# A change to a kernel

A Trainium2 kernel in Tile for eight cores. Each change is traced through the code before it is run; then its result is given, and at the end why.

## The inputs

From the reference program:

~~~python
kernel_name = 'mk_vit_tower_postln_d1_tok_img1024_r4_00a1e9'
~~~

The reference program's inputs, by name, type and shape, before any split over the cores:

~~~text
x: bfloat16 [8, 3, 256, 256]
L0_tok_scharr: bfloat16 [2, 1, 3, 3]
L0_attn_A_log: bfloat16 [64]
L0_attn_D: bfloat16 [256]
L0_attn_C_re: bfloat16 [256, 64]
L0_attn_C_im: bfloat16 [256, 64]
L0_attn_log_dt: bfloat16 [256]
L0_ffn_Wr1: bfloat16 [256, 64]
L0_ffn_br1: bfloat16 [64]
L0_ffn_Wr2: bfloat16 [64, 8]
L0_ffn_br2: bfloat16 [8]
L0_ffn_Ws1: bfloat16 [256, 1024]
L0_ffn_bs1: bfloat16 [1024]
L0_ffn_Ws2: bfloat16 [1024, 256]
L0_ffn_bs2: bfloat16 [256]
L0_ffn_We1: bfloat16 [8, 256, 1024]
L0_ffn_be1: bfloat16 [8, 1024]
L0_ffn_We2: bfloat16 [8, 1024, 256]
L0_ffn_be2: bfloat16 [8, 256]
~~~

## The kernel

This version passes the check below.

~~~python
import numpy as np
import ml_dtypes
from concourse import mybir
import concourse.bass as bass
from concourse.libnrt import PhysicalAddress
from concourse.replica_groups import get_dma_mask_from_physical
BF = mybir.dt.bfloat16
F32 = mybir.dt.float32
U32 = mybir.dt.uint32
ALU = mybir.AluOpType
ACTF = mybir.ActivationFunctionType
AX = mybir.AxisListType
def input_shard_spec():
    sh = ("core_a", "core_b", "hbm")
    return {
        "x": (sh, None, None, None),
        "L0_attn_log_dt": (sh,),
        "L0_attn_D": (sh,),
        "L0_attn_C_re": (sh, None),
    }
def _consts():
    bf = ml_dtypes.bfloat16
    p = np.arange(128)
    eye = np.eye(128)
    sdn = np.zeros((128, 128))
    sdn[p[:-1], p[1:]] = 1.0
    sup = np.zeros((128, 128))
    sup[p[1:], p[:-1]] = 1.0
    hi = lambda v: float(np.float32(v).astype(bf))
    cst = np.concatenate([sdn, eye, eye, sup, eye * hi(0.2989), eye * hi(0.114), eye * hi(0.587), eye * (0.587 - hi(0.587))], axis=1)
    th = 2 * np.pi * (np.arange(256) + 0.25) / 256
    l = (2 * p[:, None] + np.arange(2)[None, :])
    ang = l[:, :, None] * th[None, None, :]
    fm = np.concatenate([np.cos(ang), np.sin(ang)], axis=2)
    lo = (2 * p[None, :] + np.arange(2)[:, None]).reshape(-1)
    ang2 = th[:, None] * lo[None, :]
    gc = (np.cos(ang2) / 512).reshape(2, 128, 256).transpose(1, 0, 2)
    gs = (np.sin(ang2) / 512).reshape(2, 128, 256).transpose(1, 0, 2)
    gm = np.stack([gc, gs], axis=1)
    it = np.zeros((16, 16, 128))
    for i in range(16):
        it[i, i] = -2.0 * p
    return (cst.astype(bf), fm.astype(bf).reshape(128, 1024), gm.astype(bf).reshape(128, 1024),
            it.astype(bf).reshape(16, 2048))
def _core(arm, rank):
    target = arm.logical - arm.logical % 8 + rank
    for ph in range(128):
        pa = PhysicalAddress.from_phys(ph, node_id=arm.pa.node_id)
        if pa.to_logical() == target:
            return pa
    raise AssertionError(target)
def _route(arm, dst):
    to = _core(arm, dst)
    return to.pnc, to.rid, get_dma_mask_from_physical(arm.pa.phys, to.phys)
def _route_mask(arm, src, dst):
    return get_dma_mask_from_physical(_core(arm, src).phys, _core(arm, dst).phys)
def kernel(tc, ins, outs):
    nc = tc.nc
    out = outs[0]
    groups = [list(range(8))]
    cst_d, fm_d, gm_d, it_d = [nc.inline_tensor(c, name=n) for c, n in zip(_consts(), ("cst", "fmat", "gmat", "iotab"))]
    V, S, G, T = nc.vector, nc.scalar, nc.gpsimd, nc.tensor
    import contextlib
    with contextlib.ExitStack() as es:
        pool = es.enter_context(tc.sbuf_pool(name="sb", bufs=1))
        wk = es.enter_context(tc.sbuf_pool(name="wk", bufs=2))
        ps = es.enter_context(tc.psum_pool(name="ps", bufs=1))
        def sb(shape, dt, name):
            return pool.tile(shape, dt, name=name)
        zz = sb([128, 512], BF, "zz")
        V.memset(zz[:], 0.0)
        ones = sb([1, 128], BF, "ones")
        V.memset(ones[:], 1.0)
        dmy = sb([1, 2], F32, "dmy")
        S.activation(dmy[:, 0:1], ones[:, 0:1], ACTF.Exp)
        pw = ps.tile([128, 512], F32, name="pw", tag="po", bufs=2)
        for _ in range(7):
            T.matmul(pw[:], zz[:, 0:128], zz[:], start=True, stop=True)
        xt = sb([128, 3, 512], BF, "xt")
        nc.sync.dma_start(out=xt[:], in_=ins["x"][0].rearrange("c (p a) w -> p c (a w)", p=128))
        alr = sb([16, 64], BF, "alr")
        ldc = sb([16, 2], BF, "ldc")
        ld = ins["L0_attn_log_dt"]
        cre = ins["L0_attn_C_re"]
        nc.scalar.dma_start(out=ldc[:], in_=ld[:].rearrange("(c i) -> i c", c=2))
        nc.scalar.dma_start(out=alr[:], in_=ins["L0_attn_A_log"][:].unsqueeze(0).to_broadcast([16, 64]))
        iot = sb([16, 16, 128], BF, "iot")
        sch = sb([128, 18], BF, "sch")
        nc.gpsimd.dma_start(out=sch[:], in_=ins["L0_tok_scharr"][:, :, :, :].rearrange("k o a b -> (o k a b)").unsqueeze(0).to_broadcast([128, 18]))
        nc.gpsimd.dma_start(out=iot[:].rearrange("i a b -> i (a b)"), in_=it_d[:, :])
        cst = sb([128, 1024], BF, "cst")
        nc.sync.dma_start(out=cst[:], in_=cst_d[:, :])
        crow = sb([16, 128], BF, "crow")
        nc.scalar.dma_start(out=crow[:].rearrange("i (c n) -> i c n", c=2), in_=cre[:, :].rearrange("(c i) n -> i c n", c=2))
        fm = sb([128, 2, 512], BF, "fm")
        nc.sync.dma_start(out=fm[:].rearrange("p a b -> p (a b)"), in_=fm_d[:, :])
        drow = sb([1, 32], BF, "drow")
        nc.gpsimd.dma_start(out=drow[:], in_=ins["L0_attn_D"][:].unsqueeze(0))
        gm = sb([128, 2, 2, 256], BF, "gm")
        nc.sync.dma_start(out=gm[:].rearrange("p a b c -> p (a b c)"), in_=gm_d[:, :])
        ident = cst[:, 128:256]
        wr1 = sb([128, 2, 64], BF, "wr1")
        nc.sync.dma_start(out=wr1[:], in_=ins["L0_ffn_Wr1"][:, :].rearrange("(k p) r -> p k r", p=128))
        wr2 = sb([65, 8], BF, "wr2")
        nc.sync.dma_start(out=wr2[0:64, :], in_=ins["L0_ffn_Wr2"][:, :])
        nc.sync.dma_start(out=wr2[64:65, :], in_=ins["L0_ffn_br2"][:].unsqueeze(0))
        br1 = sb([64, 1], BF, "br1")
        nc.sync.dma_start(out=br1[:], in_=ins["L0_ffn_br1"][:].unsqueeze(1))
        brow = sb([72, 128], BF, "brow")
        nc.sync.dma_start(out=brow[0:64, :], in_=ins["L0_ffn_be1"][:, :].rearrange("e (t p) -> (e t) p", p=128))
        nc.sync.dma_start(out=brow[64:72, :], in_=ins["L0_ffn_bs1"][:].rearrange("(t p) -> t p", p=128))
        be2 = sb([8, 256], BF, "be2")
        nc.sync.dma_start(out=be2[:], in_=ins["L0_ffn_be2"][:, :])
        bs2 = sb([1, 256], BF, "bs2")
        nc.sync.dma_start(out=bs2[:], in_=ins["L0_ffn_bs2"][:].unsqueeze(0))
        w1 = [sb([128, 2, 1024], BF, f"w1_{e}") for e in range(9)]
        w2 = [sb([128, 8, 256], BF, f"w2_{e}") for e in range(9)]
        wdma = []
        for e in range(9):
            s1 = ins["L0_ffn_Ws1"][:, :] if e == 0 else ins["L0_ffn_We1"][e - 1]
            s2 = ins["L0_ffn_Ws2"][:, :] if e == 0 else ins["L0_ffn_We2"][e - 1]
            wdma.append(nc.sync.dma_start(out=w1[e][:], in_=s1.rearrange("(k p) i -> p k i", p=128)))
            wdma.append(nc.sync.dma_start(out=w2[e][:], in_=s2.rearrange("(k p) i -> p k i", p=128)))
        ldcf = sb([16, 2], F32, "ldcf")
        V.tensor_copy(ldcf[:], ldc[:])
        scT = sb([16, 128], BF, "scT")
        for c in range(2):
            S.activation(scT[:, c * 64:(c + 1) * 64], alr[:], ACTF.Exp, bias=ldcf[:, c:c + 1])
        pst = ps.tile([128, 16], BF, name="pst", tag="tr", bufs=2)
        T.transpose(pst[:], scT[:], ident[0:16, 0:16])
        e1 = sb([128, 16], F32, "e1")
        ee = sb([128, 16, 128], BF, "ee")
        for q in range(4):
            pa = ps.tile([128, 512], F32, name="pa", tag="mm", bufs=4)
            T.matmul(pa[:], scT[:], iot[:, 4 * q:4 * q + 4, :].rearrange("i a b -> i (a b)"), start=True, stop=True)
            S.activation(ee[:, 4 * q:4 * q + 4, :].rearrange("p a b -> p (a b)"), pa[:], ACTF.Exp)
        S.activation(e1[:], pst[:], ACTF.Exp, scale=-1.0)
        S.activation(dmy[:, 1:2], dmy[:, 0:1], ACTF.Silu)
        pc = ps.tile([128, 16], BF, name="pc", tag="tr", bufs=2)
        T.transpose(pc[:], crow[:], ident[0:16, 0:16])
        rr = sb([128, 16, 2, 2], BF, "rr")
        G.memset(rr[:], 0.0)
        for c in range(2):
            P = slice(c * 64, (c + 1) * 64)
            V.tensor_copy(rr[P, :, c, 0], pc[P, :])
            V.tensor_tensor(rr[P, :, c, 1], e1[P, :], pc[P, :], op=ALU.mult)
        pk = ps.tile([128, 16, 2, 2], F32, name="pk", tag="mm", bufs=4)
        for i in range(16):
            T.matmul(pk[:, i].rearrange("p a b -> p (a b)"), ee[:, i, :], rr[:, i].rearrange("p a b -> p (a b)"), start=True, stop=True)
        kt = sb([128, 2, 2, 16], BF, "kt")
        V.tensor_copy(kt[:], pk[:].rearrange("p i c q -> p q c i"))
        d1 = sb([1, 32], BF, "d1")
        V.tensor_scalar(d1[:], drow[:], 1.0, None, op0=ALU.add)
        pf = ps.tile([128, 2, 2, 32], F32, name="pf", tag="mm", bufs=4)
        for ri in range(2):
            for ft in range(2):
                o = pf[:, ri, ft, :]
                cs = slice(ri * 256 + ft * 128, ri * 256 + ft * 128 + 128)
                T.matmul(o, fm[:, 0, cs], kt[:, 0].rearrange("p c i -> p (c i)"), start=True, stop=False)
                T.matmul(o, fm[:, 1, cs], kt[:, 1].rearrange("p c i -> p (c i)"), start=False, stop=(ri == 1))
                if ri == 0:
                    T.matmul(o, ones[:], d1[:], start=False, stop=True)
        kf = sb([128, 3, 64], BF, "kf")
        V.tensor_copy(kf[:, 1:3, :], pf[:].rearrange("p r t j -> p r (t j)"))
        kcp = S.activation(kf[:, 0, :], pf[:, 1].rearrange("p t j -> p (t j)"), ACTF.Copy, scale=-1.0)
        kall = sb([128, 8, 192], BF, "kall")
        with tc.collective(replica_groups=groups, shared_outs=[kall[:]], sems=1) as cc:
            (recv,) = cc.sems
            cc.remote_dma_broadcast_einops(kall[:], kf[:].rearrange("p b f -> p (b f)"), remote_sem=recv, repeat="R p f -> S p R f")
            cc.wait_inc(recv, 16, acquire=[kall[:]])
        for d in wdma:
            tc.add_manual_dep(d.ins, kcp.ins.name, mybir.DependencyInfo(mybir.DependencyClass.Sync, mybir.DependencyReason.DATA), reason="after kf")
        scf = sb([128, 18], F32, "scf")
        V.tensor_copy(scf[:], sch[:])
        g = sb([128, 2, 258], BF, "g")
        G.memset(g[:, :, 0:1], 0.0)
        G.memset(g[:, :, 257:258], 0.0)
        pgr = ps.tile([128, 2, 256], F32, name="pgr", tag="mm", bufs=4)
        for j, ch in enumerate((0, 2, 1, 1)):
            T.matmul(pgr[:].rearrange("p a w -> p (a w)"), cst[:, 512 + 128 * j:640 + 128 * j], xt[:, ch], start=(j == 0), stop=(j == 3))
        S.copy(g[:, 0, 1:257], pgr[:, 0])
        V.tensor_copy(g[:, 1, 1:257], pgr[:, 1])
        bm = sb([128, 6, 384], BF, "bm")
        for k in range(2):
            for dx in range(3):
                idx = k * 3 + dx
                sv = [scf[:, k * 9 + dy * 3 + dx: k * 9 + dy * 3 + dx + 1] for dy in range(3)]
                G.tensor_scalar(bm[:, idx, 0:128], ident, sv[1], None, op0=ALU.mult)
                tb = wk.tile([128, 256], BF, name="tb")
                V.tensor_scalar(tb[:], cst[:, 0:256], sv[0], None, op0=ALU.mult)
                V.scalar_tensor_tensor(bm[:, idx, 128:384], cst[:, 256:512], sv[2], tb[:], op0=ALU.mult, op1=ALU.add)
        pe = []
        for k in range(2):
            pk2 = ps.tile([128, 2, 256], F32, name=f"pe{k}", tag="mm", bufs=4)
            for ao in range(2):
                n = 0
                for dx in range(3):
                    for ai in range(2):
                        m = 0 if ai == ao else (1 if ao == 0 else 2)
                        T.matmul(pk2[:, ao, :], bm[:, k * 3 + dx, m * 128:(m + 1) * 128], g[:, ai, dx:dx + 256], start=(n == 0), stop=(n == 5))
                        n += 1
            pe.append(pk2)
        ab = sb([128, 2, 256], F32, "ab")
        ab2 = sb([128, 2, 256], F32, "ab2")
        h = sb([128, 2, 256], BF, "h")
        S.activation(ab[:], pe[0][:], ACTF.Abs)
        for a in range(2):
            S.activation(ab2[:, a], pe[1][:, a], ACTF.Abs)
            V.tensor_tensor(h[:, a], ab[:, a], ab2[:, a], op=ALU.add)
        us = sb([128, 2, 2, 256], BF, "us")
        for ri in range(2):
            pu = ps.tile([128, 2, 256], F32, name="pu", tag="mm", bufs=4)
            for ft in range(2):
                cs = slice(ri * 256 + ft * 128, ri * 256 + ft * 128 + 128)
                for a in range(2):
                    T.matmul(pu[:, ft, :], fm[:, a, cs], h[:, a, :], start=(a == 0), stop=(a == 1))
            (S.copy if ri == 0 else V.tensor_copy)(us[:, ri], pu[:])
        pr = sb([128, 2, 2, 512], BF, "pr")
        kv = kall[:].rearrange("p r (b t j) -> p b t r j", b=3, t=2)
        for src in range(2):
            for o in range(2):
                (G if (src, o) == (0, 1) else V).tensor_tensor(pr[:, src, o].rearrange("p (t r j) -> p t r j", t=2, r=8),
                                us[:, src].rearrange("p t (r j) -> p t r j", r=8),
                                kv[:, (1 + o) if src == 0 else o], op=ALU.mult)
        py = ps.tile([128, 2, 256], F32, name="py", tag="mm", bufs=4)
        for a in range(2):
            n = 0
            for src in range(2):
                for o in range(2):
                    for ft in range(2):
                        T.matmul(py[:, a, :], gm[:, o, ft, a * 128:(a + 1) * 128], pr[:, src, o, ft * 256:(ft + 1) * 256], start=(n == 0), stop=(n == 7))
                        n += 1
        mhalf = sb([128, 2], F32, "mhalf")
        G.memset(mhalf[:], -0.5)
        def layernorm(src, dst, tag):
            st = sb([128, 2, 6], F32, f"st{tag}")
            mv = sb([128, 2, 2], F32, f"mv{tag}")
            rs = sb([128, 2], F32, f"rs{tag}")
            for a in range(2):
                V.bn_stats(st[:, a], src[:, a])
                V.bn_aggr(mv[:, a], st[:, a])
            V.tensor_scalar(rs[:], mv[:, :, 1], 1e-5, None, op0=ALU.add)
            G.tensor_tensor(rs[:], rs[:], mhalf[:], op=ALU.pow)
            nb = sb([128, 1], F32, f"nb{tag}")
            V.scalar_tensor_tensor(nb[:], mv[:, 0, 0:1], -1.0, rs[:, 0:1], op0=ALU.mult, op1=ALU.mult)
            S.activation(dst[:, 0], src[:, 0], ACTF.Identity, scale=rs[:, 0:1], bias=nb[:])
            V.tensor_scalar(dst[:, 1], src[:, 1], mv[:, 1, 0:1], rs[:, 1:2], op0=ALU.subtract, op1=ALU.mult)
        h1 = sb([128, 2, 256], BF, "h1")
        layernorm(py, h1, "a")
        pt = ps.tile([128, 2, 256], BF, name="pt", tag="tr", bufs=2)
        for a in range(2):
            for k in range(2):
                T.transpose(pt[:, k, a * 128:(a + 1) * 128], h1[:, a, k * 128:(k + 1) * 128], ident)
        hT = sb([128, 2, 256], BF, "hT")
        V.tensor_copy(hT[:], pt[:])
        pb = ps.tile([128, 72], BF, name="pb", tag="tr", bufs=2)
        T.transpose(pb[:], brow[:], ident[0:72, 0:72])
        bcol = sb([128, 72], F32, "bcol")
        V.tensor_copy(bcol[:], pb[:])
        br1f = sb([64, 1], F32, "br1f")
        V.tensor_copy(br1f[:], br1[:])
        p1 = ps.tile([64, 256], F32, name="p1", tag="mm", bufs=4)
        for k in range(2):
            T.matmul(p1[:], wr1[:, k, :], hT[:, k, :], start=(k == 0), stop=(k == 1))
        r1 = sb([65, 256], F32, "r1")
        wr2f = sb([65, 8], F32, "wr2f")
        G.tensor_copy(wr2f[:], wr2[:])
        G.memset(r1[64:65, :], 1.0)
        S.activation(r1[0:64, :], p1[:], ACTF.Relu, bias=br1f[:])
        pl = ps.tile([128, 2, 8], F32, name="pl", tag="mm", bufs=4)
        for a in range(2):
            T.matmul(pl[:, a, :], r1[:, a * 128:(a + 1) * 128], wr2f[:], start=True, stop=True)
        lg = sb([128, 2, 8], F32, "lg")
        V.tensor_copy(lg[:], pl[:])
        mx = sb([128, 2, 8], F32, "mx")
        mi = sb([128, 2, 8], U32, "mi")
        for a in range(2):
            V.max(mx[:, a], lg[:, a])
            V.max_index(mi[:, a], mx[:, a], lg[:, a])
        mif = sb([128, 2, 2], F32, "mif")
        V.tensor_copy(mif[:], mi[:, :, 0:2])
        df = sb([128, 2, 8], F32, "df")
        for a in range(2):
            V.tensor_scalar(df[:, a], mx[:, a], mx[:, a, 0:1], None, op0=ALU.subtract)
        th = sb([128, 2, 8], F32, "th")
        S.activation(th[:], df[:], ACTF.Tanh, scale=0.5)
        den = sb([128, 2, 8], F32, "den")
        V.tensor_scalar(den[:], th[:], -1.0, 1.0, op0=ALU.mult, op1=ALU.add)
        V.reciprocal(den[:], den[:])
        ex = sb([128, 2, 8], F32, "ex")
        V.scalar_tensor_tensor(ex[:], th[:], 1.0, den[:], op0=ALU.add, op1=ALU.mult)
        sm = sb([128, 2], F32, "sm")
        V.reduce_sum(sm[:], ex[:], axis=AX.X)
        V.reciprocal(sm[:], sm[:])
        dd = sb([128, 2], F32, "dd")
        V.tensor_scalar(dd[:], ex[:, :, 1], -1.0, 1.0, op0=ALU.mult, op1=ALU.add)
        V.tensor_tensor(dd[:], dd[:], sm[:], op=ALU.mult)
        wt = sb([128, 2, 2], F32, "wt")
        tt = sb([128, 2], F32, "tt")
        S.activation(tt[:], dd[:], ACTF.Tanh, scale=0.25)
        V.tensor_scalar(wt[:, :, 0], tt[:], 0.5, 0.5, op0=ALU.mult, op1=ALU.add)
        V.tensor_scalar(wt[:, :, 1], tt[:], -0.5, 0.5, op0=ALU.mult, op1=ALU.add)
        io8 = sb([128, 8], F32, "io8")
        for e in range(8):
            G.memset(io8[:, e:e + 1], float(e))
        gt = sb([128, 2, 8], F32, "gt")
        g2 = sb([128, 2, 8], F32, "g2")
        for a in range(2):
            V.tensor_scalar(gt[:, a], io8[:], mif[:, a, 0:1], wt[:, a, 0:1], op0=ALU.is_equal, op1=ALU.mult)
            V.tensor_scalar(g2[:, a], io8[:], mif[:, a, 1:2], wt[:, a, 1:2], op0=ALU.is_equal, op1=ALU.mult)
        V.tensor_tensor(gt[:], gt[:], g2[:], op=ALU.add)
        gtb = sb([128, 2, 8], BF, "gtb")
        V.tensor_copy(gtb[:], gt[:])
        pg = ps.tile([8, 256], BF, name="pg", tag="tr", bufs=2)
        for a in range(2):
            T.transpose(pg[:, a * 128:(a + 1) * 128], gtb[:, a], ident)
        gT = sb([8, 256], BF, "gT")
        V.tensor_copy(gT[:], pg[:])
        onec = sb([128, 1], BF, "onec")
        V.memset(onec[:], 1.0)
        pn = ps.tile([1, 8], F32, name="pn", tag="tr", bufs=2)
        for a in range(2):
            T.matmul(pn[:], onec[:], gtb[:, a], start=(a == 0), stop=(a == 1))
        flag = sb([1, 8], mybir.dt.int32, "flag")
        V.tensor_scalar(flag[:], pn[:], 0.0, None, op0=ALU.is_gt)
        ENG = mybir.EngineType
        _, fl = nc.values_load_multi_w_load_instructions(flag[:], engines=[ENG.PE, ENG.Activation, ENG.DVE], min_val=0, max_val=1, skip_runtime_bounds_check_because="result of a comparison")
        acc = sb([128, 2, 256], F32, "acc")
        V.tensor_copy(acc[:], h1[:])
        def expert(e):
            ac = wk.tile([128, 8, 256], BF, name="ac")
            po = ps.tile([128, 2, 256], F32, name="po", tag="po", bufs=2)
            def mm2(it):
                for a in range(2):
                    T.matmul(po[:, a, :], ac[:, it, a * 128:(a + 1) * 128], w2[e][:, it, :], start=(it == 0 and a == 0), stop=(it == 7 and e > 0), skip_group_check=True)
            for t in range(4):
                pm = ps.tile([128, 2, 256], F32, name="pm", tag="mm", bufs=4)
                for u in range(2):
                    it = 2 * t + u
                    for k in range(2):
                        T.matmul(pm[:, u, :], w1[e][:, k, it * 128:(it + 1) * 128], hT[:, k, :], start=(k == 0), stop=(k == 1))
                    bc = (64 + it) if e == 0 else ((e - 1) * 8 + it)
                    S.activation(ac[:, it, :], pm[:, u, :], ACTF.Silu, bias=bcol[:, bc:bc + 1])
            for it in range(8):
                mm2(it)
            if e == 0:
                for a in range(2):
                    T.matmul(po[:, a, :], ones[:], bs2[:], start=False, stop=False, skip_group_check=True)
                    T.matmul(po[:, a, :], gT[:, a * 128:(a + 1) * 128], be2[:], start=False, stop=True, skip_group_check=True)
                V.tensor_tensor(acc[:], po[:], acc[:], op=ALU.add)
            else:
                for a in range(2):
                    V.scalar_tensor_tensor(acc[:, a], po[:, a], gt[:, a, e - 1:e], acc[:, a], op0=ALU.mult, op1=ALU.add)
        expert(0)
        for e in range(1, 9):
            with tc.If(fl[e - 1] > 0):
                expert(e)
        o = sb([128, 2, 256], BF, "o")
        layernorm(acc, o, "b")
        every = sb([128, 8, 512], BF, "every")
        with tc.collective(replica_groups=groups, shared_outs=[every[:]], sems=1) as cc:
            (recv,) = cc.sems
            for arm in tc.SwitchCoreId([mybir.EngineType.Pool], n=128):
                r = arm.logical % 8
                if r:
                    pid, rid, mask = _route(arm, 0)
                    cc.remote_dma(every[:, r, :], o[:].rearrange("p a m -> p (a m)"), remote_sem=recv, pid=pid, routing_id=rid, dma_engine_mask=mask)
                else:
                    cc.wait_entry_barrier(synchronizes=[])
                    n = sum(bin(_route_mask(arm, k, 0)).count("1") for k in range(1, 8))
                    cc.wait_inc(recv, n, acquire=[every[:]])
        me = nc.sync.partition_id()
        with tc.If(me == 0):
            ov = out[:, :, :].rearrange("b (p a) m -> p b (a m)", p=128)
            nc.sync.dma_start(out=ov[:, 0], in_=o[:].rearrange("p a m -> p (a m)"))
            nc.sync.dma_start(out=ov[:, 1:8], in_=every[:, 1:8])
~~~

## The check

Each version is built for the chip and then run in the instruction-level simulator with its race detector on. The run must end, and the outputs must be finite and agree with the reference within bounds. A version can fail by a data race, a semaphore race, a deadlock, NaN or inf, wrong values, a read of memory that it has not written, or a refusal by the build. The simulator fills memory that was never written with NaN and refuses most reads of bytes that still belong to an earlier tile. Tile gives a tile its slot at its first write; tiles of one tag take their slots in the order in which the code first writes them, while other ready work may be reordered; a deadlock over slots is found when the kernel is built.

## Change 1, to the kernel above

~~~diff
--- before.py
+++ after.py
@@ -1,3 +1,4 @@
+import contextlib
 import numpy as np
 import ml_dtypes
 from concourse import mybir
@@ -18,16 +19,12 @@
         "L0_attn_D": (sh,),
         "L0_attn_C_re": (sh, None),
     }
+GRAY_SCALE = 1.430805
+def _gray_weights():
+    return [float(np.float32(w * GRAY_SCALE).astype(ml_dtypes.bfloat16)) for w in (0.2989, 0.587, 0.114)]
 def _consts():
     bf = ml_dtypes.bfloat16
     p = np.arange(128)
-    eye = np.eye(128)
-    sdn = np.zeros((128, 128))
-    sdn[p[:-1], p[1:]] = 1.0
-    sup = np.zeros((128, 128))
-    sup[p[1:], p[:-1]] = 1.0
-    hi = lambda v: float(np.float32(v).astype(bf))
-    cst = np.concatenate([sdn, eye, eye, sup, eye * hi(0.2989), eye * hi(0.114), eye * hi(0.587), eye * (0.587 - hi(0.587))], axis=1)
     th = 2 * np.pi * (np.arange(256) + 0.25) / 256
     l = (2 * p[:, None] + np.arange(2)[None, :])
     ang = l[:, :, None] * th[None, None, :]
@@ -40,8 +37,7 @@
     it = np.zeros((16, 16, 128))
     for i in range(16):
         it[i, i] = -2.0 * p
-    return (cst.astype(bf), fm.astype(bf).reshape(128, 1024), gm.astype(bf).reshape(128, 1024),
-            it.astype(bf).reshape(16, 2048))
+    return fm.astype(bf).reshape(128, 1024), gm.astype(bf).reshape(128, 1024), it.astype(bf).reshape(16, 2048)
 def _core(arm, rank):
     target = arm.logical - arm.logical % 8 + rank
     for ph in range(128):
@@ -58,74 +54,104 @@
     nc = tc.nc
     out = outs[0]
     groups = [list(range(8))]
-    cst_d, fm_d, gm_d, it_d = [nc.inline_tensor(c, name=n) for c, n in zip(_consts(), ("cst", "fmat", "gmat", "iotab"))]
+    fm_d, gm_d, it_d = [nc.inline_tensor(c, name=n) for c, n in zip(_consts(), ("fmat", "gmat", "iotab"))]
+    ENG = mybir.EngineType
     V, S, G, T = nc.vector, nc.scalar, nc.gpsimd, nc.tensor
-    import contextlib
     with contextlib.ExitStack() as es:
         pool = es.enter_context(tc.sbuf_pool(name="sb", bufs=1))
         wk = es.enter_context(tc.sbuf_pool(name="wk", bufs=2))
         ps = es.enter_context(tc.psum_pool(name="ps", bufs=1))
         def sb(shape, dt, name):
             return pool.tile(shape, dt, name=name)
+        man = es.enter_context(contextlib.ExitStack())
+        man.enter_context(tc.manual_schedule(engines={ENG.PE, ENG.Activation, ENG.DVE, ENG.Pool, ENG.SP}))
+        def load(eng, shape, src, name, view=lambda t: t[:]):
+            t = sb(shape, BF, name)
+            eng.dma_start(out=view(t), in_=src)
+            return t
+        I = lambda n: ins["L0_" + n]
+        xt = load(nc.sync, [128, 3, 512], ins["x"][0].rearrange("c (p a) w -> p c (a w)", p=128), "xt")
+        ldc = load(nc.sync, [16, 2], I("attn_log_dt")[:].rearrange("(c i) -> i c", c=2), "ldc")
+        alr = load(nc.sync, [16, 64], I("attn_A_log")[:].unsqueeze(0).to_broadcast([16, 64]), "alr")
+        sch = load(nc.sync, [128, 18], I("tok_scharr")[:, :, :, :].rearrange("k o a b -> (o k a b)").unsqueeze(0).to_broadcast([128, 18]), "sch")
+        iot = load(nc.sync, [16, 16, 128], it_d[:, :], "iot", lambda t: t[:].rearrange("i a b -> i (a b)"))
+        crow = load(nc.sync, [16, 128], I("attn_C_re")[:, :].rearrange("(c i) n -> i c n", c=2), "crow", lambda t: t[:].rearrange("i (c n) -> i c n", c=2))
+        fm = load(nc.sync, [128, 2, 512], fm_d[:, :], "fm", lambda t: t[:].rearrange("p a b -> p (a b)"))
+        drow = load(nc.sync, [1, 32], I("attn_D")[:].unsqueeze(0), "drow")
+        gm = sb([128, 3, 2, 256], BF, "gm")
+        nc.sync.dma_start(out=gm[:, 0:2].rearrange("p a b c -> p (a b c)"), in_=gm_d[:, :])
+        w1 = [sb([128, 2, 1024], BF, f"w1_{e}") for e in range(9)]
+        w2 = [sb([128, 8, 256], BF, f"w2_{e}") for e in range(9)]
+        def wload(e):
+            s1 = I("ffn_Ws1")[:, :] if e == 0 else I("ffn_We1")[e - 1]
+            s2 = I("ffn_Ws2")[:, :] if e == 0 else I("ffn_We2")[e - 1]
+            return [nc.sync.dma_start(out=w1[e][:], in_=s1.rearrange("(k p) i -> p k i", p=128)),
+                    nc.sync.dma_start(out=w2[e][:], in_=s2.rearrange("(k p) i -> p k i", p=128))]
+        wload(0)
+        wr1 = load(nc.sync, [128, 2, 64], I("ffn_Wr1")[:, :].rearrange("(k p) r -> p k r", p=128), "wr1")
+        wr2 = sb([65, 8], BF, "wr2")
+        nc.sync.dma_start(out=wr2[0:64, :], in_=I("ffn_Wr2")[:, :])
+        nc.sync.dma_start(out=wr2[64:65, :], in_=I("ffn_br2")[:].unsqueeze(0))
+        br1 = load(nc.sync, [64, 1], I("ffn_br1")[:].unsqueeze(1), "br1")
+        brow = sb([72, 128], BF, "brow")
+        nc.sync.dma_start(out=brow[0:64, :], in_=I("ffn_be1")[:, :].rearrange("e (t p) -> (e t) p", p=128))
+        nc.sync.dma_start(out=brow[64:72, :], in_=I("ffn_bs1")[:].rearrange("(t p) -> t p", p=128))
+        be2 = load(nc.sync, [8, 256], I("ffn_be2")[:, :], "be2")
+        bs2 = load(nc.sync, [1, 256], I("ffn_bs2")[:].unsqueeze(0), "bs2")
+        wdma = []
+        for e in range(1, 9):
+            wdma += wload(e)
         zz = sb([128, 512], BF, "zz")
         V.memset(zz[:], 0.0)
         ones = sb([1, 128], BF, "ones")
         V.memset(ones[:], 1.0)
+        onec = sb([128, 1], BF, "onec")
+        V.memset(onec[:], 1.0)
         dmy = sb([1, 2], F32, "dmy")
         S.activation(dmy[:, 0:1], ones[:, 0:1], ACTF.Exp)
-        pw = ps.tile([128, 512], F32, name="pw", tag="po", bufs=2)
-        for _ in range(7):
-            T.matmul(pw[:], zz[:, 0:128], zz[:], start=True, stop=True)
-        xt = sb([128, 3, 512], BF, "xt")
-        nc.sync.dma_start(out=xt[:], in_=ins["x"][0].rearrange("c (p a) w -> p c (a w)", p=128))
-        alr = sb([16, 64], BF, "alr")
-        ldc = sb([16, 2], BF, "ldc")
-        ld = ins["L0_attn_log_dt"]
-        cre = ins["L0_attn_C_re"]
-        nc.scalar.dma_start(out=ldc[:], in_=ld[:].rearrange("(c i) -> i c", c=2))
-        nc.scalar.dma_start(out=alr[:], in_=ins["L0_attn_A_log"][:].unsqueeze(0).to_broadcast([16, 64]))
-        iot = sb([16, 16, 128], BF, "iot")
-        sch = sb([128, 18], BF, "sch")
-        nc.gpsimd.dma_start(out=sch[:], in_=ins["L0_tok_scharr"][:, :, :, :].rearrange("k o a b -> (o k a b)").unsqueeze(0).to_broadcast([128, 18]))
-        nc.gpsimd.dma_start(out=iot[:].rearrange("i a b -> i (a b)"), in_=it_d[:, :])
-        cst = sb([128, 1024], BF, "cst")
-        nc.sync.dma_start(out=cst[:], in_=cst_d[:, :])
-        crow = sb([16, 128], BF, "crow")
-        nc.scalar.dma_start(out=crow[:].rearrange("i (c n) -> i c n", c=2), in_=cre[:, :].rearrange("(c i) n -> i c n", c=2))
-        fm = sb([128, 2, 512], BF, "fm")
-        nc.sync.dma_start(out=fm[:].rearrange("p a b -> p (a b)"), in_=fm_d[:, :])
-        drow = sb([1, 32], BF, "drow")
-        nc.gpsimd.dma_start(out=drow[:], in_=ins["L0_attn_D"][:].unsqueeze(0))
-        gm = sb([128, 2, 2, 256], BF, "gm")
-        nc.sync.dma_start(out=gm[:].rearrange("p a b c -> p (a b c)"), in_=gm_d[:, :])
-        ident = cst[:, 128:256]
-        wr1 = sb([128, 2, 64], BF, "wr1")
-        nc.sync.dma_start(out=wr1[:], in_=ins["L0_ffn_Wr1"][:, :].rearrange("(k p) r -> p k r", p=128))
-        wr2 = sb([65, 8], BF, "wr2")
-        nc.sync.dma_start(out=wr2[0:64, :], in_=ins["L0_ffn_Wr2"][:, :])
-        nc.sync.dma_start(out=wr2[64:65, :], in_=ins["L0_ffn_br2"][:].unsqueeze(0))
-        br1 = sb([64, 1], BF, "br1")
-        nc.sync.dma_start(out=br1[:], in_=ins["L0_ffn_br1"][:].unsqueeze(1))
-        brow = sb([72, 128], BF, "brow")
-        nc.sync.dma_start(out=brow[0:64, :], in_=ins["L0_ffn_be1"][:, :].rearrange("e (t p) -> (e t) p", p=128))
-        nc.sync.dma_start(out=brow[64:72, :], in_=ins["L0_ffn_bs1"][:].rearrange("(t p) -> t p", p=128))
-        be2 = sb([8, 256], BF, "be2")
-        nc.sync.dma_start(out=be2[:], in_=ins["L0_ffn_be2"][:, :])
-        bs2 = sb([1, 256], BF, "bs2")
-        nc.sync.dma_start(out=bs2[:], in_=ins["L0_ffn_bs2"][:].unsqueeze(0))
-        w1 = [sb([128, 2, 1024], BF, f"w1_{e}") for e in range(9)]
-        w2 = [sb([128, 8, 256], BF, f"w2_{e}") for e in range(9)]
-        wdma = []
-        for e in range(9):
-            s1 = ins["L0_ffn_Ws1"][:, :] if e == 0 else ins["L0_ffn_We1"][e - 1]
-            s2 = ins["L0_ffn_Ws2"][:, :] if e == 0 else ins["L0_ffn_We2"][e - 1]
-            wdma.append(nc.sync.dma_start(out=w1[e][:], in_=s1.rearrange("(k p) i -> p k i", p=128)))
-            wdma.append(nc.sync.dma_start(out=w2[e][:], in_=s2.rearrange("(k p) i -> p k i", p=128)))
+        cst = sb([128, 3, 128], BF, "cst")
+        G.affine_select(out=cst[:], in_=zz[:, 0:384].rearrange("p (a b) -> p a b", a=3), pattern=[[1, 3], [1, 128]],
+                        compare_op=ALU.not_equal, fill=1.0, base=-1, channel_multiplier=-1)
+        ident = cst[:, 1]
+        g = sb([128, 2, 258], BF, "g")
+        G.memset(g[:, :, 0:1], 0.0)
+        G.memset(g[:, :, 257:258], 0.0)
+        rr = sb([128, 16, 2, 2], BF, "rr")
+        G.memset(rr[:], 0.0)
+        io8 = sb([128, 8], F32, "io8")
+        for e in range(8):
+            G.memset(io8[:, e:e + 1], float(e))
+        r1 = sb([65, 256], F32, "r1")
+        G.memset(r1[64:65, :], 1.0)
+        def warm(n, cols=512):
+            pw = ps.tile([128, 512], F32, name="pw", tag="tr", bufs=2)
+            for _ in range(n):
+                T.matmul(pw[:, 0:cols], zz[:, 0:128], zz[:, 0:cols], start=True, stop=True)
+        warm(6)
+        wi = sb([128, 3, 128], BF, "wi")
+        for ch, w in enumerate(_gray_weights()):
+            V.tensor_scalar(wi[:, ch], ident, w, None, op0=ALU.mult)
+        pgr = ps.tile([128, 2, 256], F32, name="pgr", tag="po", bufs=2)
+        for ch in range(3):
+            T.matmul(pgr[:].rearrange("p a w -> p (a w)"), wi[:, ch], xt[:, ch], start=(ch == 0), stop=(ch == 2))
         ldcf = sb([16, 2], F32, "ldcf")
         V.tensor_copy(ldcf[:], ldc[:])
+        scf = sb([128, 18], F32, "scf")
+        V.tensor_copy(scf[:], sch[:])
         scT = sb([16, 128], BF, "scT")
         for c in range(2):
             S.activation(scT[:, c * 64:(c + 1) * 64], alr[:], ACTF.Exp, bias=ldcf[:, c:c + 1])
+        bm = sb([128, 6, 384], BF, "bm")
+        cf = cst[:].rearrange("p a b -> p (a b)")
+        def bands(k, dx):
+            idx = k * 3 + dx
+            sv = [scf[:, k * 9 + dy * 3 + dx: k * 9 + dy * 3 + dx + 1] for dy in range(3)]
+            G.tensor_scalar(bm[:, idx, 0:128], ident, sv[1], None, op0=ALU.mult)
+            tb = wk.tile([128, 256], BF, name="tb")
+            V.tensor_scalar(tb[:], cf[:, 0:256], sv[0], None, op0=ALU.mult)
+            V.scalar_tensor_tensor(bm[:, idx, 128:384], cf[:, 128:384], sv[2], tb[:], op0=ALU.mult, op1=ALU.add)
+        for dx in range(3):
+            bands(0, dx)
         pst = ps.tile([128, 16], BF, name="pst", tag="tr", bufs=2)
         T.transpose(pst[:], scT[:], ident[0:16, 0:16])
         e1 = sb([128, 16], F32, "e1")
@@ -134,23 +160,43 @@
             pa = ps.tile([128, 512], F32, name="pa", tag="mm", bufs=4)
             T.matmul(pa[:], scT[:], iot[:, 4 * q:4 * q + 4, :].rearrange("i a b -> i (a b)"), start=True, stop=True)
             S.activation(ee[:, 4 * q:4 * q + 4, :].rearrange("p a b -> p (a b)"), pa[:], ACTF.Exp)
+            if q == 0:
+                S.copy(g[:, 0, 1:257], pgr[:, 0])
+                V.tensor_copy(g[:, 1, 1:257], pgr[:, 1])
         S.activation(e1[:], pst[:], ACTF.Exp, scale=-1.0)
-        S.activation(dmy[:, 1:2], dmy[:, 0:1], ACTF.Silu)
         pc = ps.tile([128, 16], BF, name="pc", tag="tr", bufs=2)
         T.transpose(pc[:], crow[:], ident[0:16, 0:16])
-        rr = sb([128, 16, 2, 2], BF, "rr")
-        G.memset(rr[:], 0.0)
         for c in range(2):
             P = slice(c * 64, (c + 1) * 64)
             V.tensor_copy(rr[P, :, c, 0], pc[P, :])
-            V.tensor_tensor(rr[P, :, c, 1], e1[P, :], pc[P, :], op=ALU.mult)
+        for dx in range(3):
+            bands(1, dx)
+        for c in range(2):
+            P = slice(c * 64, (c + 1) * 64)
+            V.tensor_tensor(rr[P, :, c, 1], e1[P, :], rr[P, :, c, 0], op=ALU.mult)
+        d1 = sb([1, 32], BF, "d1")
+        V.tensor_scalar(d1[:], drow[:], 1.0, None, op0=ALU.add)
+        def conv(pe, k, dx):
+            for ao in range(2):
+                for ai in range(2):
+                    m = 0 if ai == ao else (1 if ao == 0 else 2)
+                    T.matmul(pe[:, ao, :], bm[:, k * 3 + dx, m * 128:(m + 1) * 128], g[:, ai, dx:dx + 256],
+                             start=(dx == 0 and ao == 0 and ai == 0), stop=(dx == 2 and ai == 1), skip_group_check=True)
+        pe0 = ps.tile([128, 2, 256], F32, name="pe0", tag="po", bufs=2)
+        pe1 = ps.tile([128, 2, 256], F32, name="pe1", tag="po", bufs=2)
+        for dx in range(3):
+            conv(pe0, 0, dx)
+        ab = sb([128, 2, 256], F32, "ab")
+        ab2 = sb([128, 2, 256], F32, "ab2")
+        S.activation(ab[:], pe0[:], ACTF.Abs, scale=1.0 / GRAY_SCALE)
+        conv(pe1, 1, 0)
+        conv(pe1, 1, 1)
         pk = ps.tile([128, 16, 2, 2], F32, name="pk", tag="mm", bufs=4)
         for i in range(16):
             T.matmul(pk[:, i].rearrange("p a b -> p (a b)"), ee[:, i, :], rr[:, i].rearrange("p a b -> p (a b)"), start=True, stop=True)
         kt = sb([128, 2, 2, 16], BF, "kt")
         V.tensor_copy(kt[:], pk[:].rearrange("p i c q -> p q c i"))
-        d1 = sb([1, 32], BF, "d1")
-        V.tensor_scalar(d1[:], drow[:], 1.0, None, op0=ALU.add)
+        conv(pe1, 1, 2)
         pf = ps.tile([128, 2, 2, 32], F32, name="pf", tag="mm", bufs=4)
         for ri in range(2):
             for ft in range(2):
@@ -160,130 +206,104 @@
                 T.matmul(o, fm[:, 1, cs], kt[:, 1].rearrange("p c i -> p (c i)"), start=False, stop=(ri == 1))
                 if ri == 0:
                     T.matmul(o, ones[:], d1[:], start=False, stop=True)
-        kf = sb([128, 3, 64], BF, "kf")
-        V.tensor_copy(kf[:, 1:3, :], pf[:].rearrange("p r t j -> p r (t j)"))
-        kcp = S.activation(kf[:, 0, :], pf[:, 1].rearrange("p t j -> p (t j)"), ACTF.Copy, scale=-1.0)
-        kall = sb([128, 8, 192], BF, "kall")
+        kf = sb([128, 2, 64], BF, "kf")
+        kcp = V.tensor_copy(kf[:], pf[:].rearrange("p r t j -> p r (t j)"))
+        G.tensor_scalar(gm[:, 2], gm[:, 0], -1.0, None, op0=ALU.mult)
+        kall = sb([128, 8, 128], BF, "kall")
         with tc.collective(replica_groups=groups, shared_outs=[kall[:]], sems=1) as cc:
             (recv,) = cc.sems
             cc.remote_dma_broadcast_einops(kall[:], kf[:].rearrange("p b f -> p (b f)"), remote_sem=recv, repeat="R p f -> S p R f")
             cc.wait_inc(recv, 16, acquire=[kall[:]])
         for d in wdma:
             tc.add_manual_dep(d.ins, kcp.ins.name, mybir.DependencyInfo(mybir.DependencyClass.Sync, mybir.DependencyReason.DATA), reason="after kf")
-        scf = sb([128, 18], F32, "scf")
-        V.tensor_copy(scf[:], sch[:])
-        g = sb([128, 2, 258], BF, "g")
-        G.memset(g[:, :, 0:1], 0.0)
-        G.memset(g[:, :, 257:258], 0.0)
-        pgr = ps.tile([128, 2, 256], F32, name="pgr", tag="mm", bufs=4)
-        for j, ch in enumerate((0, 2, 1, 1)):
-            T.matmul(pgr[:].rearrange("p a w -> p (a w)"), cst[:, 512 + 128 * j:640 + 128 * j], xt[:, ch], start=(j == 0), stop=(j == 3))
-        S.copy(g[:, 0, 1:257], pgr[:, 0])
-        V.tensor_copy(g[:, 1, 1:257], pgr[:, 1])
-        bm = sb([128, 6, 384], BF, "bm")
-        for k in range(2):
-            for dx in range(3):
-                idx = k * 3 + dx
-                sv = [scf[:, k * 9 + dy * 3 + dx: k * 9 + dy * 3 + dx + 1] for dy in range(3)]
-                G.tensor_scalar(bm[:, idx, 0:128], ident, sv[1], None, op0=ALU.mult)
-                tb = wk.tile([128, 256], BF, name="tb")
-                V.tensor_scalar(tb[:], cst[:, 0:256], sv[0], None, op0=ALU.mult)
-                V.scalar_tensor_tensor(bm[:, idx, 128:384], cst[:, 256:512], sv[2], tb[:], op0=ALU.mult, op1=ALU.add)
-        pe = []
-        for k in range(2):
-            pk2 = ps.tile([128, 2, 256], F32, name=f"pe{k}", tag="mm", bufs=4)
-            for ao in range(2):
-                n = 0
-                for dx in range(3):
-                    for ai in range(2):
-                        m = 0 if ai == ao else (1 if ao == 0 else 2)
-                        T.matmul(pk2[:, ao, :], bm[:, k * 3 + dx, m * 128:(m + 1) * 128], g[:, ai, dx:dx + 256], start=(n == 0), stop=(n == 5))
-                        n += 1
-            pe.append(pk2)
-        ab = sb([128, 2, 256], F32, "ab")
-        ab2 = sb([128, 2, 256], F32, "ab2")
         h = sb([128, 2, 256], BF, "h")
-        S.activation(ab[:], pe[0][:], ACTF.Abs)
-        for a in range(2):
-            S.activation(ab2[:, a], pe[1][:, a], ACTF.Abs)
+        for a in range(2):
+            S.activation(ab2[:, a], pe1[:, a], ACTF.Abs, scale=1.0 / GRAY_SCALE)
             V.tensor_tensor(h[:, a], ab[:, a], ab2[:, a], op=ALU.add)
         us = sb([128, 2, 2, 256], BF, "us")
         for ri in range(2):
-            pu = ps.tile([128, 2, 256], F32, name="pu", tag="mm", bufs=4)
-            for ft in range(2):
-                cs = slice(ri * 256 + ft * 128, ri * 256 + ft * 128 + 128)
-                for a in range(2):
-                    T.matmul(pu[:, ft, :], fm[:, a, cs], h[:, a, :], start=(a == 0), stop=(a == 1))
-            (S.copy if ri == 0 else V.tensor_copy)(us[:, ri], pu[:])
+            pu = ps.tile([128, 2, 256], F32, name="pu", tag="po", bufs=2)
+            for a in range(2):
+                for ft in range(2):
+                    cs = slice(ri * 256 + ft * 128, ri * 256 + ft * 128 + 128)
+                    T.matmul(pu[:, ft, :], fm[:, a, cs], h[:, a, :], start=(a == 0 and ft == 0), stop=(a == 1), skip_group_check=True)
+            S.copy(us[:, ri], pu[:])
+        S.activation(dmy[:, 1:2], dmy[:, 0:1], ACTF.Silu)
         pr = sb([128, 2, 2, 512], BF, "pr")
-        kv = kall[:].rearrange("p r (b t j) -> p b t r j", b=3, t=2)
+        kv = kall[:].rearrange("p r (b t j) -> p b t r j", b=2, t=2)
+        py = [ps.tile([128, 256], F32, name=f"py{a}", tag="mm", bufs=4) for a in range(2)]
+        warm(3)
         for src in range(2):
             for o in range(2):
-                (G if (src, o) == (0, 1) else V).tensor_tensor(pr[:, src, o].rearrange("p (t r j) -> p t r j", t=2, r=8),
+                V.tensor_tensor(pr[:, src, o].rearrange("p (t r j) -> p t r j", t=2, r=8),
                                 us[:, src].rearrange("p t (r j) -> p t r j", r=8),
-                                kv[:, (1 + o) if src == 0 else o], op=ALU.mult)
-        py = ps.tile([128, 2, 256], F32, name="py", tag="mm", bufs=4)
-        for a in range(2):
-            n = 0
-            for src in range(2):
+                                kv[:, src ^ o], op=ALU.mult)
+            for a in range(2):
                 for o in range(2):
+                    gi = 1 if o else (2 if src else 0)
                     for ft in range(2):
-                        T.matmul(py[:, a, :], gm[:, o, ft, a * 128:(a + 1) * 128], pr[:, src, o, ft * 256:(ft + 1) * 256], start=(n == 0), stop=(n == 7))
-                        n += 1
-        mhalf = sb([128, 2], F32, "mhalf")
-        G.memset(mhalf[:], -0.5)
+                        T.matmul(py[a][:], gm[:, gi, ft, a * 128:(a + 1) * 128], pr[:, src, o, ft * 256:(ft + 1) * 256],
+                                 start=(src == 0 and o == 0 and ft == 0), stop=(src == 1 and o == 1 and ft == 1))
         def layernorm(src, dst, tag):
             st = sb([128, 2, 6], F32, f"st{tag}")
             mv = sb([128, 2, 2], F32, f"mv{tag}")
             rs = sb([128, 2], F32, f"rs{tag}")
+            nb = sb([128, 1], F32, f"nb{tag}")
             for a in range(2):
-                V.bn_stats(st[:, a], src[:, a])
+                V.bn_stats(st[:, a], src[a])
                 V.bn_aggr(mv[:, a], st[:, a])
-            V.tensor_scalar(rs[:], mv[:, :, 1], 1e-5, None, op0=ALU.add)
-            G.tensor_tensor(rs[:], rs[:], mhalf[:], op=ALU.pow)
-            nb = sb([128, 1], F32, f"nb{tag}")
+                G.tensor_scalar(rs[:, a:a + 1], mv[:, a, 1:2], 1e-5, -0.5, op0=ALU.add, op1=ALU.pow)
             V.scalar_tensor_tensor(nb[:], mv[:, 0, 0:1], -1.0, rs[:, 0:1], op0=ALU.mult, op1=ALU.mult)
-            S.activation(dst[:, 0], src[:, 0], ACTF.Identity, scale=rs[:, 0:1], bias=nb[:])
-            V.tensor_scalar(dst[:, 1], src[:, 1], mv[:, 1, 0:1], rs[:, 1:2], op0=ALU.subtract, op1=ALU.mult)
-        h1 = sb([128, 2, 256], BF, "h1")
-        layernorm(py, h1, "a")
-        pt = ps.tile([128, 2, 256], BF, name="pt", tag="tr", bufs=2)
-        for a in range(2):
-            for k in range(2):
-                T.transpose(pt[:, k, a * 128:(a + 1) * 128], h1[:, a, k * 128:(k + 1) * 128], ident)
-        hT = sb([128, 2, 256], BF, "hT")
-        V.tensor_copy(hT[:], pt[:])
+            S.activation(dst[0], src[0], ACTF.Identity, scale=rs[:, 0:1], bias=nb[:])
+            V.tensor_scalar(dst[1], src[1], mv[:, 1, 0:1], rs[:, 1:2], op0=ALU.subtract, op1=ALU.mult)
         pb = ps.tile([128, 72], BF, name="pb", tag="tr", bufs=2)
         T.transpose(pb[:], brow[:], ident[0:72, 0:72])
-        bcol = sb([128, 72], F32, "bcol")
-        V.tensor_copy(bcol[:], pb[:])
         br1f = sb([64, 1], F32, "br1f")
         V.tensor_copy(br1f[:], br1[:])
+        wr2f = sb([65, 8], F32, "wr2f")
+        V.tensor_copy(wr2f[:], wr2[:])
+        bcol = sb([128, 72], F32, "bcol")
+        h1 = sb([128, 2, 256], BF, "h1")
+        layernorm([py[0][:], py[1][:]], [h1[:, 0], h1[:, 1]], "a")
+        S.copy(bcol[:], pb[:])
+        warm(8)
+        hT = sb([128, 2, 256], BF, "hT")
+        for a in range(2):
+            pt = ps.tile([128, 2, 128], BF, name="pt", tag="po", bufs=2)
+            for k in range(2):
+                T.transpose(pt[:, k], h1[:, a, k * 128:(k + 1) * 128], ident)
+            (S.copy if a == 0 else V.tensor_copy)(hT[:, :, a * 128:(a + 1) * 128], pt[:])
         p1 = ps.tile([64, 256], F32, name="p1", tag="mm", bufs=4)
         for k in range(2):
             T.matmul(p1[:], wr1[:, k, :], hT[:, k, :], start=(k == 0), stop=(k == 1))
-        r1 = sb([65, 256], F32, "r1")
-        wr2f = sb([65, 8], F32, "wr2f")
-        G.tensor_copy(wr2f[:], wr2[:])
-        G.memset(r1[64:65, :], 1.0)
-        S.activation(r1[0:64, :], p1[:], ACTF.Relu, bias=br1f[:])
-        pl = ps.tile([128, 2, 8], F32, name="pl", tag="mm", bufs=4)
+        V.tensor_scalar(r1[0:64, :], p1[:], br1f[:], 0.0, op0=ALU.add, op1=ALU.max)
+        man.close()
+        pl = ps.tile([128, 2, 8], F32, name="pl", tag="tr", bufs=2)
         for a in range(2):
             T.matmul(pl[:, a, :], r1[:, a * 128:(a + 1) * 128], wr2f[:], start=True, stop=True)
         lg = sb([128, 2, 8], F32, "lg")
         V.tensor_copy(lg[:], pl[:])
         mx = sb([128, 2, 8], F32, "mx")
         mi = sb([128, 2, 8], U32, "mi")
+        msk = sb([128, 2, 8], BF, "msk")
+        df = sb([128, 2, 8], F32, "df")
         for a in range(2):
             V.max(mx[:, a], lg[:, a])
+            V.tensor_scalar(msk[:, a], lg[:, a], mx[:, a, 1:2], None, op0=ALU.is_ge)
+        pn = ps.tile([1, 8], F32, name="pn", tag="tr", bufs=2)
+        for a in range(2):
+            T.matmul(pn[:], onec[:], msk[:, a], start=(a == 0), stop=(a == 1))
+        for a in range(2):
+            V.tensor_scalar(df[:, a], mx[:, a], mx[:, a, 0:1], None, op0=ALU.subtract)
+        th = sb([128, 2, 8], F32, "th")
+        S.activation(th[:], df[:], ACTF.Tanh, scale=0.5)
+        flag = sb([1, 8], mybir.dt.int32, "flag")
+        V.tensor_scalar(flag[:], pn[:], 0.0, None, op0=ALU.is_gt)
+        _, fl = nc.values_load_multi_w_load_instructions(flag[:], engines=[ENG.PE, ENG.Activation, ENG.DVE], min_val=0, max_val=1, skip_runtime_bounds_check_because="result of a comparison")
+        for a in range(2):
             V.max_index(mi[:, a], mx[:, a], lg[:, a])
         mif = sb([128, 2, 2], F32, "mif")
         V.tensor_copy(mif[:], mi[:, :, 0:2])
-        df = sb([128, 2, 8], F32, "df")
-        for a in range(2):
-            V.tensor_scalar(df[:, a], mx[:, a], mx[:, a, 0:1], None, op0=ALU.subtract)
-        th = sb([128, 2, 8], F32, "th")
-        S.activation(th[:], df[:], ACTF.Tanh, scale=0.5)
         den = sb([128, 2, 8], F32, "den")
         V.tensor_scalar(den[:], th[:], -1.0, 1.0, op0=ALU.mult, op1=ALU.add)
         V.reciprocal(den[:], den[:])
@@ -300,9 +320,6 @@
         S.activation(tt[:], dd[:], ACTF.Tanh, scale=0.25)
         V.tensor_scalar(wt[:, :, 0], tt[:], 0.5, 0.5, op0=ALU.mult, op1=ALU.add)
         V.tensor_scalar(wt[:, :, 1], tt[:], -0.5, 0.5, op0=ALU.mult, op1=ALU.add)
-        io8 = sb([128, 8], F32, "io8")
-        for e in range(8):
-            G.memset(io8[:, e:e + 1], float(e))
         gt = sb([128, 2, 8], F32, "gt")
         g2 = sb([128, 2, 8], F32, "g2")
         for a in range(2):
@@ -316,17 +333,7 @@
             T.transpose(pg[:, a * 128:(a + 1) * 128], gtb[:, a], ident)
         gT = sb([8, 256], BF, "gT")
         V.tensor_copy(gT[:], pg[:])
-        onec = sb([128, 1], BF, "onec")
-        V.memset(onec[:], 1.0)
-        pn = ps.tile([1, 8], F32, name="pn", tag="tr", bufs=2)
-        for a in range(2):
-            T.matmul(pn[:], onec[:], gtb[:, a], start=(a == 0), stop=(a == 1))
-        flag = sb([1, 8], mybir.dt.int32, "flag")
-        V.tensor_scalar(flag[:], pn[:], 0.0, None, op0=ALU.is_gt)
-        ENG = mybir.EngineType
-        _, fl = nc.values_load_multi_w_load_instructions(flag[:], engines=[ENG.PE, ENG.Activation, ENG.DVE], min_val=0, max_val=1, skip_runtime_bounds_check_because="result of a comparison")
         acc = sb([128, 2, 256], F32, "acc")
-        V.tensor_copy(acc[:], h1[:])
         def expert(e):
             ac = wk.tile([128, 8, 256], BF, name="ac")
             po = ps.tile([128, 2, 256], F32, name="po", tag="po", bufs=2)
@@ -347,7 +354,7 @@
                 for a in range(2):
                     T.matmul(po[:, a, :], ones[:], bs2[:], start=False, stop=False, skip_group_check=True)
                     T.matmul(po[:, a, :], gT[:, a * 128:(a + 1) * 128], be2[:], start=False, stop=True, skip_group_check=True)
-                V.tensor_tensor(acc[:], po[:], acc[:], op=ALU.add)
+                V.tensor_tensor(acc[:], po[:], h1[:], op=ALU.add)
             else:
                 for a in range(2):
                     V.scalar_tensor_tensor(acc[:, a], po[:, a], gt[:, a, e - 1:e], acc[:, a], op0=ALU.mult, op1=ALU.add)
@@ -356,7 +363,7 @@
             with tc.If(fl[e - 1] > 0):
                 expert(e)
         o = sb([128, 2, 256], BF, "o")
-        layernorm(acc, o, "b")
+        layernorm([acc[:, 0], acc[:, 1]], [o[:, 0], o[:, 1]], "b")
         every = sb([128, 8, 512], BF, "every")
         with tc.collective(replica_groups=groups, shared_outs=[every[:]], sems=1) as cc:
             (recv,) = cc.sems
~~~

### Trace

1. The diff, hunk by hunk.
 - `_consts` drops `cst`. `_gray_weights` scales by 1.430805.
 - Loads all move to `nc.sync`, and `gm` gains a third plane. Expert 0's weights load early, and `wdma` now holds experts 1 to 8.
 - `tc.manual_schedule` covers five engines up to `man.close()`.
 - `cst` `[128,3,128]` comes from `affine_select`. Several memsets move up, and `warm` uses tag `tr`.
 - `wi`/`pgr` use three matmuls, with `pgr` in tag `po`. `bands` and `conv` split the stencil, with `pe0`/`pe1` in `po`.
 - `kf` and `kall` lose the negated plane. `pu` moves to `po`, and `py` becomes two `mm` tiles.
 - `layernorm` uses a Pool add/pow. `pt` becomes two `po` tiles, and Relu moves to VectorE.
 - `msk` feeds `pn` and `flag`, and `acc` starts from `h1`.

2. Does `affine_select` reproduce the old matrices? The expression is a + b - p - 1, kept where nonzero and filled with 1 where zero, so a one sits at b = p + 1 - a. For a=0 that is b=p+1, the old `sdn`. For a=1 it is the identity. For a=2 it is b=p-1, the old `sup`. The input `zz[:, 0:384]` is memset by VectorE first. `cf[:, 0:256]` is [sdn, eye] and `cf[:, 128:384]` is [eye, sup], equal to the old slices.

3. Do the gray weights round badly? 0.2989·s = 0.42767, which is 218.97 steps of 2^-9, giving 0.427734. 0.587·s = 0.83988, which is 215.01 steps of 2^-8, giving 0.839844. 0.114·s = 0.16311, which is 167.03 steps of 2^-10, giving 0.163086. Relative errors are at most about 1.7e-4. Channel order 0,1,2 matches the weights. Both `Abs` calls carry `scale=1.0 / GRAY_SCALE`, so the factor is undone before `h`.

4. Interleaved groups in one bank: does a start flag wipe a sum? `pe0` is 2·256·4 = 2048 bytes, one bank. Start is true only at dx=0, ao=0, ai=0, the first matmul there. At ao=1, ai=0 the bits of columns 256 to 511 are clear, so it overwrites; ai=1 adds. At dx=1 and dx=2 all add, with no further start. `pe1` behaves the same even though `pk` runs between its dx=1 and dx=2, because `pk` is an `mm` tile in another bank. `pu` starts only at a=0, ft=0; ft=1 overwrites, then a=1 adds to both. The Trainium skill's PSUM page names exactly this idiom for disjoint columns. `py0` and `py1` are separate tiles, so their alternation across `src` shares no bits.

5. Is the sign algebra kept without the -im plane? `kf` is [re, im]. `kv[:, src ^ o]` gives (0,0) re, (0,1) im, (1,0) im, (1,1) re. The old table had -im at (1,0). That case now uses `gi` 2, where `gm[:, 2]` is minus `gm[:, 0]`, written by Pool after the DMA and before the matmul reads. `o=1` uses plane 1. Products agree. `kall` is 8·128 elements, split as b=2, t=2, j=32. The receive count of 16 stays with the same eight-way broadcast; only the row length shrank.

6. Can fixed program order plus slots form a cycle?
 - `tr` order: pw, pst, pc, pw, pb, pw, pl, pn, pg. `pc` follows the warm matmuls; the second `pw` follows `e1`'s read of `pst`; `pb` follows the `rr` copies; `pl` follows `S.copy(bcol)`. All those readers are issued without needing the later tile.
 - `po`: pgr, pe0, pe1, pu, pu, pt, pt. `pe1` needs the `g` copies, which `pe0` already needed. The first `pu` needs `ab` read; the second needs `ab2`, needed for `h` anyway. Each `pt` follows a `us` copy.
 - `mm`: four pa, then pk, pf, py0, py1, p1. Each `pa` is read by an `ee` activation, and `p1` follows the `kt` copy.

7. Engine queues crosswise. ScalarE places the `g` copy after `ee` q=0, which needs `scT`, which needs `ldcf`, ahead of the `g` copy on VectorE. TensorE runs pgr, pst, pa, pc, pe0. VectorE's `rr` copies wait for `pc`, and `bands(1, dx)` follows them; TensorE needs those only at `pe1`. VectorE's `kt` waits for `pk`, whose inputs `ee` and `rr` are earlier. `kcp` waits for `pf`, after `conv(pe1, 1, 2)`, whose `bm` is earlier. No ring appears.

8. Does SP block on `wdma`, now traced before `kcp`? Those 16 transfers wait for `kcp`. Everything `kcp` needs (`xt`, `ldc`, `alr`, `iot`, `crow`, `fm`, `drow`, `sch`) precedes them in SP's order, and so do `wr1` to `bs2` and expert 0. The edge points to a later-traced instruction, on another queue, and because everything `kcp` needs precedes the 16 transfers on SP, the queue order stays acyclic.

9. Pool legality: `bm`, `gm`, `mv` and `rs` are all SBUF tiles, so Pool touches no PSUM. `rs` is (var + 1e-5)^-0.5 per column, as before. In each `layernorm` VectorE reads each column of `rs` after Pool's write of that column, a dependency through tracked tiles. ScalarE and VectorE read `py0` and `py1` in different banks. The shared-bank `pgr` copies are a pair that Tile serialises, and no critical section lifts that tracking.

10. First reads: `rr[P, :, c, 0]` is written from `pc` before the `e1` product, with the same bf16 value. `r1` row 64 is memset by Pool; rows 0 to 63 come from add then max with 0, which is Relu. `pt` halves fill both 128-column parts of `hT`. `wr2f` reads all 65 rows after both DMAs.

11. Flags: `msk` marks logits at or above the second maximum, a superset of the selected experts. An extra flag on a tie gives gate 0, so nothing changes. `pn` counts in f32. `acc[:]` is written from `po` plus `h1` by expert 0, before any conditional expert reads it.

12. Forecast: no fault met. The riskiest new access is the start-once accumulation in `pe0`, `pe1` and `pu`, closed by `start=(dx == 0 and ao == 0 and ai == 0)` and its `pu` counterpart. Residual risk lies in `manual_schedule` with the forward dependency and in router flips from changed rounding.

Verdict before the run: it passes the check (chance of passing: 82 in 100).

### Result

The version was refused by the build.

~~~text
AssertionError: tensor_scalar on nc.gpsimd: op0=add and op1=pow must each be one of bypass, add, subtract, mult, max, min, is_equal, is_gt, is_ge, is_le, is_lt, the Pool engine's TENSOR_SCALAR op set (neuron-cc: NCC_IXCG966 "Instruction engine check failed (Pool)"; a bit-vector op pair is a Vector-engine-only form there, NCC_IBIR766). not_equal and the bit-vector ops run on nc.vector.tensor_scalar; divide, pow, mod and abs_max on neither engine's tensor_scalar
~~~

## Trying a fix

The build's message rejects a `tensor_scalar` on `nc.gpsimd` with `op0=add` and `op1=pow`. Only one printed line has that pair: `G.tensor_scalar(rs[:, a:a + 1], mv[:, a, 1:2], 1e-5, -0.5, op0=ALU.add, op1=ALU.pow)` in `layernorm`, used for tags "a" and "b". `add` is in the listed Pool set and `pow` is not, so trace step 9 checked the operands' memory but not the operation. The change replaced a VectorE add and the Pool `tensor_tensor` power against `mhalf` with this fused form, and dropped `mhalf`. VectorE is no way out, since the message refuses `pow` in either engine's `tensor_scalar`. A repair can supply the power through the `tensor_tensor` form that the first kernel used, with a written exponent tile. The add may stay on Pool, per column. The other Pool `tensor_scalar` calls, in `bands` and for `gm[:, 2]`, use `mult` alone.

~~~diff
--- before.py
+++ after.py
@@ -124,4 +124,6 @@
         r1 = sb([65, 256], F32, "r1")
         G.memset(r1[64:65, :], 1.0)
+        mhalf = sb([128, 1], F32, "mhalf")
+        G.memset(mhalf[:], -0.5)
         def warm(n, cols=512):
             pw = ps.tile([128, 512], F32, name="pw", tag="tr", bufs=2)
@@ -253,5 +255,6 @@
                 V.bn_stats(st[:, a], src[a])
                 V.bn_aggr(mv[:, a], st[:, a])
-                G.tensor_scalar(rs[:, a:a + 1], mv[:, a, 1:2], 1e-5, -0.5, op0=ALU.add, op1=ALU.pow)
+                G.tensor_scalar(rs[:, a:a + 1], mv[:, a, 1:2], 1e-5, None, op0=ALU.add)
+                G.tensor_tensor(rs[:, a:a + 1], rs[:, a:a + 1], mhalf[:], op=ALU.pow)
             V.scalar_tensor_tensor(nb[:], mv[:, 0, 0:1], -1.0, rs[:, 0:1], op0=ALU.mult, op1=ALU.mult)
             S.activation(dst[0], src[0], ACTF.Identity, scale=rs[:, 0:1], bias=nb[:])
~~~

Both Pool operations now have forms within the stated limits: a lone `add`, then the `tensor_tensor` power that the passing kernel already used. `mhalf` adds 4 bytes of data per partition and is written before either `layernorm`. The add and power touch the same partitions, and the column is updated in place as before. The remaining risk is a second refusal or a stall that the first message hid, in `manual_schedule` with the `wdma` edges, or a changed router choice. Chance of passing: 77 in 100.

The patched version passed the check.

The pass confirms that the refused op pair was the only fault the check finds here, and that neither the schedule nor the router failed the check; the patched version was not run on a chip. The patch cures the fault for the check and adds no order beyond the data's own. It gives up only the fusion of add and power, and brings `mhalf` back. No other printed Pool `tensor_scalar` needs mending.

## Why change 1 failed

The deciding rule is the builder's, printed in its message: an op is allowed per instruction and engine, and each of op0 and op1 must pass. Before the change, VectorE's `tensor_scalar` held the add alone, and `G.tensor_tensor(rs[:], rs[:], mhalf[:], op=ALU.pow)` took the power with its exponent in a tile, an instruction to which that list does not apply.

On a chip. The build refuses this version, so no program exists and nothing reaches a chip.

The trace in hindsight. Step 9 went wrong. Under the heading of Pool legality it checked that `bm`, `gm`, `mv` and `rs` lie in SBUF and that the value (var + 1e-5)^-0.5 is "as before", but not whether the instruction takes the op. The signal stood in the diff: two lines became one, run once per column, and `mhalf` was deleted. In the unchanged kernel `pow` occurs only in `tensor_tensor`, and Pool's own `tensor_scalar` uses `mult` alone. That was ground for doubt, not proof; the allowed set itself had to come from the builder's rule.

Step 8 is inexact in its word "now": the first kernel also traced its `wdma` transfers before `kcp` and gave them the same forward edge.

Step 12 named the start-once accumulation as the riskiest access and put the residual risk in `manual_schedule` and router flips. The patched version keeps all three and passed.

To carry over. When a change puts an op into a `tensor_scalar`, by fusing two instructions or by moving one to another engine, check op0 and op1 each against that instruction's op set on that engine; `pow` working in Pool's `tensor_tensor` does not make it legal in `tensor_scalar`.
